# Reworked tail of the AdaLN-FFN kernel: final RMS root, last projection tiles, read-out and store

A Trainium2 kernel in raw Bass, reviewed for correctness before it was run.

## The reference

~~~python
import numpy as np
import jax
import jax.numpy as jnp
def _softmax(x, axis=-1):
    return jax.nn.softmax(x, axis=axis)
def _gelu(x):
    return jax.nn.gelu(x, approximate=True)
def _silu(x):
    return jax.nn.silu(x)
def _sigmoid(x):
    return jax.nn.sigmoid(x)
def _layernorm(x, axis=-1, eps=1e-05):
    m = jnp.mean(x, axis=axis, keepdims=True)
    v = jnp.var(x, axis=axis, keepdims=True)
    return (x - m) / jnp.sqrt(v + eps)
def _scatter_add(tgt, idx, src, axis=0):
    return tgt.at[idx].add(src)
def _segment_sum(src, seg, n):
    return jax.ops.segment_sum(src, seg, n)
kernel_name = 'mk_adaln_ffn_d1_seqx_r4_b4e9ee'
def setup_inputs(seed: int=0):
    np.random.seed(seed)
    _w = jnp.asarray
    def _rec_inputs():
        import jax
        import jax.numpy as jnp
        _rk = jax.random.key(seed)
        x = -8.015e-05 + 0.9999 * jax.random.normal(jax.random.fold_in(_rk, 1), (32, 64, 512), jnp.float32)
        _lenS = 64 - jax.random.randint(jax.random.fold_in(_rk, 7), (32,), 0, max(1, 64 // 4) + 1, jnp.int32)
        _lenS2 = 64 - jax.random.randint(jax.random.fold_in(_rk, 8), (32,), 0, max(1, 64 // 4) + 1, jnp.int32)
        cond_1024 = 0.00191187 + 0.999416 * jax.random.normal(jax.random.fold_in(_rk, 11), (32, 256), jnp.float32)
        return (x, cond_1024)
    x, cond_1024 = _rec_inputs()
    def _L0_cond_setup():
        import jax, jax.numpy as jnp
        import numpy as np
        B, N, V_DIM, Q_DIM = (64, 100, 512, 256)
        key = jax.random.key(seed)
        k1, k2, k3, k4 = jax.random.split(key, 4)
        v = jax.random.normal(k1, (B, N, V_DIM), dtype=jnp.float32)
        q = jax.random.normal(k2, (B, Q_DIM), dtype=jnp.float32)
        W3 = jax.random.normal(k3, (Q_DIM, V_DIM), dtype=jnp.float32) * (1.0 / np.sqrt(Q_DIM))
        b3 = jnp.zeros((V_DIM,), dtype=jnp.float32)
        W2 = jax.random.normal(k4, (V_DIM, V_DIM), dtype=jnp.float32) * (1.0 / np.sqrt(V_DIM))
        b2 = jnp.zeros((V_DIM,), dtype=jnp.float32)
        return {'v': v, 'q': q, 'W3': W3, 'b3': b3, 'W2': W2, 'b2': b2}
    _L0_cond_all = _L0_cond_setup()
    _L0_cond_in = {k: v for k, v in _L0_cond_all.items() if k in ('W3', 'b3', 'W2', 'b2')}
    del _L0_cond_all
    def _L0_ffn_setup():
        import jax, jax.numpy as jnp
        import numpy as np
        DIM = 512
        HIDDEN = 2048
        GROUP = 64
        def _ternary_weight(w, group_size):
            wb = w.astype(jnp.bfloat16)
            wg = wb.reshape(-1, group_size)
            scale = jnp.clip(jnp.mean(jnp.abs(wg), axis=-1, keepdims=True), 1e-08, None)
            q = jnp.clip(jnp.round(wg / scale), -1.0, 1.0)
            qs = (q * scale).reshape(w.shape).astype(w.dtype)
            return w + jax.lax.stop_gradient(qs - w)
        def _rms_norm(x):
            eps = jnp.asarray(jnp.finfo(x.dtype).eps, x.dtype)
            ms = jnp.mean(jnp.square(x), axis=-1, keepdims=True)
            return x * jax.lax.rsqrt(ms + eps)
        key = jax.random.key(seed)
        k_x, k_fc, k_proj = jax.random.split(key, 3)
        x = jax.random.normal(k_x, (4, 1024, DIM), dtype=jnp.float32)
        W_fc = jax.random.normal(k_fc, (HIDDEN, DIM), dtype=jnp.float32) / np.sqrt(DIM)
        W_proj = jax.random.normal(k_proj, (DIM, HIDDEN), dtype=jnp.float32) / np.sqrt(HIDDEN)
        return {'x': x, 'W_fc': W_fc, 'W_proj': W_proj}
    _L0_ffn_all = _L0_ffn_setup()
    _L0_ffn_in = {k: v for k, v in _L0_ffn_all.items() if k in ('W_fc', 'W_proj')}
    del _L0_ffn_all
    return {'x': x, 'cond_1024': cond_1024, 'L0_cond_W3': _L0_cond_in['W3'], 'L0_cond_b3': _L0_cond_in['b3'], 'L0_cond_W2': _L0_cond_in['W2'], 'L0_cond_b2': _L0_cond_in['b2'], 'L0_ffn_W_fc': _L0_ffn_in['W_fc'], 'L0_ffn_W_proj': _L0_ffn_in['W_proj']}
def reference(x, cond_1024, L0_cond_W3, L0_cond_b3, L0_cond_W2, L0_cond_b2, L0_ffn_W_fc, L0_ffn_W_proj):
    import jax
    import jax.numpy as jnp
    def _L0_cond_ref(v, q, W3, b3, W2, b2):
        import jax, jax.numpy as jnp
        import numpy as np
        B, N, V_DIM, Q_DIM = (64, 100, 512, 256)
        q_emb = jax.nn.relu(q @ W3 + b3)
        n = v.shape[1]
        v_sum = jnp.sum(v, axis=1, keepdims=True)
        x = (n * v + v_sum) * q_emb[:, None, :]
        return jax.nn.relu(x @ W2 + b2)
    def _L0_ffn_ref(x, W_fc, W_proj):
        import jax, jax.numpy as jnp
        import numpy as np
        DIM = 512
        HIDDEN = 2048
        GROUP = 64
        def _ternary_weight(w, group_size):
            wb = w.astype(jnp.bfloat16)
            wg = wb.reshape(-1, group_size)
            scale = jnp.clip(jnp.mean(jnp.abs(wg), axis=-1, keepdims=True), 1e-08, None)
            q = jnp.clip(jnp.round(wg / scale), -1.0, 1.0)
            qs = (q * scale).reshape(w.shape).astype(w.dtype)
            return w + jax.lax.stop_gradient(qs - w)
        def _rms_norm(x):
            eps = jnp.asarray(jnp.finfo(x.dtype).eps, x.dtype)
            ms = jnp.mean(jnp.square(x), axis=-1, keepdims=True)
            return x * jax.lax.rsqrt(ms + eps)
        w1 = _ternary_weight(W_fc, GROUP)
        h = jnp.einsum('bsd,hd->bsh', x, w1)
        h = jnp.square(jax.nn.relu(h))
        hn = _rms_norm(h)
        w2 = _ternary_weight(W_proj, GROUP)
        return jnp.einsum('bsh,dh->bsd', hn, w2)
    x = x + _L0_ffn_ref(_L0_cond_ref(x, cond_1024, L0_cond_W3, L0_cond_b3, L0_cond_W2, L0_cond_b2), L0_ffn_W_fc, L0_ffn_W_proj)
    return x
_drawn_inputs = setup_inputs
def setup_inputs(seed=0):
    import zlib
    import numpy as np
    out = dict(_drawn_inputs(seed))
    spreads = {'L0_cond_b3': (0.0, 0.1), 'L0_cond_b2': (0.0, 0.1)}
    factors = {}
    for name, (base, spread) in spreads.items():
        noise = np.random.default_rng([zlib.crc32(name.encode()), seed]).standard_normal(out[name].shape)
        drawn = base * np.exp(spread * noise) if base else spread * noise
        out[name] = jnp.asarray(drawn.astype(out[name].dtype))
    for name, factor in factors.items():
        out[name] = (out[name] * factor).astype(out[name].dtype)
    return out
~~~

## The kernel before

This version passed the check below.

~~~python
from contextlib import ExitStack
import concourse.bass as bass
from concourse import mybir
ALU = mybir.AluOpType
ACT = mybir.ActivationFunctionType
AX = mybir.AxisListType
F32 = mybir.dt.float32
F32R = mybir.dt.float32r
BF16 = mybir.dt.bfloat16
P = 128
BANK = 512
TERN_GROUP = 64
MIN_SCALE = 1e-8
RMS_EPS = 2.0 ** -23
RAW_RING = 3
READ_RING = 3
RING = 2
ACC_RING = 3
SQ_RING = 2
AHEAD = 2
QUAD = 32
WARM_UP = 7
def wait(engine, semaphore, count):
    if count > 0:
        engine.wait_ge(semaphore, count)
def adaln_ffn(
    nc: bass.Bass,
    x: bass.AP,
    cond: bass.AP,
    w_q: bass.AP,
    b_q: bass.AP,
    w_v: bass.AP,
    b_v: bass.AP,
    w_fc: bass.AP,
    w_proj: bass.AP,
    out: bass.AP,
):
    BATCHES, N, D = x.shape
    Q = cond.shape[1]
    H = w_fc.shape[0]
    GROUPS = BATCHES * N // BANK
    TT = BANK // P
    KD = D // P
    KQ = Q // P
    HJ = H // P
    GB = BANK // N
    SG = 2 * BANK // TERN_GROUP
    UNITS = GROUPS * KD
    TILES = GROUPS * HJ
    assert D == BANK and GROUPS == 4 and TT == 4 and KD == 4
    STRETCHES = [(0, 0, HJ // 2), (1, 0, HJ), (0, HJ // 2, HJ), (2, 0, HJ), (3, 0, HJ)]
    TILE_AT = [(r, g, j) for r, (g, first, end) in enumerate(STRETCHES) for j in range(first, end)]
    START = [sum(end - first for _, first, end in STRETCHES[:r]) for r in range(len(STRETCHES) + 1)]
    def opens(v):
        return v in START
    def closes(v):
        return v + 1 in START
    def fc_pair(a):
        return w_fc[2 * a * P:2 * (a + 1) * P, :].rearrange("(i p) d -> p i d", p=P), 2 * a
    def proj_pair(c, a):
        return (w_proj[2 * a * P:2 * (a + 1) * P, c * BANK:(c + 1) * BANK].rearrange("(i p) h -> p i h", p=P),
                HJ + KD * c + 2 * a)
    PAIRS = []
    for c in range(HJ // TT):
        PAIRS += [fc_pair(2 * c), fc_pair(2 * c + 1), proj_pair(c, 0), proj_pair(c, 1)]
    def ready_pairs(at):
        return [first for _, first in PAIRS].index(at // 2 * 2) + 1
    STEP_AT_UNIT = {0: 0, 2: 1, 3: 2, 7: 3, 9: 4, 11: 5, 12: 6, 14: 7}
    STEP_AT_TILE = {1: 8, 3: 9, 5: 10, 10: 11, 12: 12, 14: 13, 16: 14, 18: 15}
    SUMS_OF_UNIT = [[[], [], [0, 1, 2, 3], []], [[0], [1], [2, 3], []], [[0], [1], [2, 3], []]]
    def sums_by_vector(g, k):
        return g > 0
    def added_before(g, k):
        return len([1 for a in range(g + 1) for b in range(KD if a < g else k) if sums_by_vector(a, b)])
    def scaled_before(g, k):
        return KD * g + k - added_before(g, k)
    KEEP_AT_TILE = {19: 14, 20: 15}
    x_rows = x.rearrange("b n d -> (b n) d").rearrange("(g t p) d -> g p t d", p=P, t=TT)
    out_rows = out.rearrange("b n d -> (b n) d").rearrange("(g t p) d -> g t p d", p=P, t=TT)
    with ExitStack() as ctx:
        def sb(name, shape, dt):
            return ctx.enter_context(nc.sbuf_tensor(name, shape, dt))
        def psum(name, shape, dt):
            return ctx.enter_context(nc.psum_tensor(name, shape, dt))
        def sem(name):
            return ctx.enter_context(nc.semaphore(name))
        w_t = sb("w_t", [P, 2 * HJ, BANK], F32R)
        h0_hi = sb("h0_hi", [P, KD, GROUPS * BANK], F32R)
        h0_lo = sb("h0_lo", [P, KD, GROUPS * BANK], F32R)
        x1_t = sb("x1_t", [P, RING, KD, BANK], F32)
        x_sb = sb("x_sb", [P, TT, D], F32)
        wv_sb = sb("wv_sb", [P, KD, D], F32)
        with nc.sbuf_tensor("x_odd", [P, TT, D], F32) as x_odd:
            pass
        y_hi = sb("y_hi", [P, RING, BANK], F32R)
        y_lo = sb("y_lo", [P, RING, BANK], F32R)
        raw = sb("raw", [P, RAW_RING, 2 * BANK], F32)
        w_abs = sb("w_abs", [P, READ_RING, 2 * BANK], BF16)
        w_sign = sb("w_sign", [P, READ_RING, 2 * BANK], BF16)
        w_scale = sb("w_scale", [P, RING, 2 * BANK], BF16)
        w_tern = sb("w_tern", [P, RING, 2 * BANK], BF16)
        w_turned = sb("w_turned", [P, 2 * TT, P], BF16)
        h0_f = sb("h0_f", [P, RING, BANK], F32)
        sum_mat = sb("sum_mat", [P, P], F32)
        ident_f = sb("ident_f", [P, P], F32)
        q_t = sb("q_t", [P, KD, BATCHES], F32)
        ones = sb("ones", [P, 1], F32)
        bq_t = sb("bq_t", [P, KD], F32)
        bv_t = sb("bv_t", [P, KD], F32)
        abs_sum = sb("abs_sum", [P, SG], F32)
        scale = sb("scale", [P, RING, SG], BF16)
        mean_sq = sb("mean_sq", [P, TT], F32)
        root = sb("root", [P, TT], F32)
        rstd = sb("rstd", [P, TT], F32)
        batch_sum = sb("batch_sum", [P, GB], F32)
        wq_sb = x1_t[:, 1, 0:KQ, :]
        cond_sb = h0_f[0:BATCHES, 0, 0:Q]
        cond_t = h0_f[:, 1, 0:KQ * BATCHES].rearrange("p (k b) -> p k b", k=KQ)
        x_of = [x_sb, x_odd]
        x_res = x_sb
        rstd0 = h0_f[:, 0, 0:TT]
        rsq = h0_f[:, 0, TT:2 * TT]
        half = h0_f[:, 0, 2 * TT:3 * TT]
        quad_mat = h0_f[:, 1, 0:P]
        part_sq = h0_f[:, 0, P:P + BANK // QUAD]
        partial = x1_t[:, 0]
        relu_y = x1_t[:, 1, 0:RING, :]
        y = x1_t[:, 1, RING:2 * RING, :]
        y_sq = wv_sb[:, 0:SQ_RING, :]
        sq_acc = wv_sb[:, SQ_RING:SQ_RING + 2, :]
        zeros = nc.const_aps.tensor(0.0, [P, P], F32)
        ps_out = psum("ps_out", [P, TT, BANK], F32)
        ps_acc = psum("ps_acc", [P, ACC_RING, BANK], F32)
        ps_x = psum("ps_x", [P, BANK], F32)
        ps_sq = ps_x[:, 0:BANK // QUAD]
        ident_ready = sem("ident_ready")
        consts_ready = sem("consts_ready")
        quad_made = sem("quad_made")
        cleared = sem("cleared")
        cond_loaded = sem("cond_loaded")
        wq_loaded = sem("wq_loaded")
        bq_loaded = sem("bq_loaded")
        bv_loaded = sem("bv_loaded")
        wv_loaded = [sem(f"wv_loaded{i}") for i in range(KD)]
        x0_loaded = [sem(f"x0_loaded{t}") for t in range(TT)]
        x_loaded = [sem(f"x_loaded{i}") for i in range(2)]
        res_loaded = sem("res_loaded")
        raw_loaded = [sem(f"raw_loaded{i}") for i in range(RAW_RING)]
        condt_done = sem("condt_done")
        condt_ready = sem("condt_ready")
        q_done = sem("q_done")
        q_ready = sem("q_ready")
        xt_done = sem("xt_done")
        summed = sem("summed")
        x1_ready = sem("x1_ready")
        x1_added = sem("x1_added")
        x1_scaled = sem("x1_scaled")
        h0_done = sem("h0_done")
        h0_relued = sem("h0_relued")
        h0_hi_done = sem("h0_hi_done")
        h0_split = sem("h0_split")
        abs_ready = sem("abs_ready")
        sign_ready = sem("sign_ready")
        sum_ready = sem("sum_ready")
        scale_ready = sem("scale_ready")
        spread_ready = sem("spread_ready")
        masked = sem("masked")
        picked = sem("picked")
        tern_ready = sem("tern_ready")
        turned = sem("turned")
        wt_ready = sem("wt_ready")
        hid_done = sem("hid_done")
        relued = sem("relued")
        y_ready = sem("y_ready")
        sq_ready = sem("sq_ready")
        sq_added = sem("sq_added")
        hi_done = sem("hi_done")
        split = sem("split")
        projected = sem("projected")
        tile_summed = sem("tile_summed")
        sq_summed = sem("sq_summed")
        part_summed = sem("part_summed")
        mean_ready = sem("mean_ready")
        root_ready = sem("root_ready")
        newton = sem("newton")
        rstd_ready = sem("rstd_ready")
        finished = sem("finished")
        merged = sem("merged")
        stored = sem("stored")
        block = ctx.enter_context(nc.Block())
        def projected_at(v):
            r, g, j = TILE_AT[v]
            return (tile_summed, TT * (r + 1)) if closes(v) else (projected, v + 1 - r)
        def x1_made(g, k):
            return (x1_scaled, added_before(g, k) + 1) if sums_by_vector(g, k) else (x1_ready, scaled_before(g, k) + 1)
        def x_read(g, k):
            return (x1_added, added_before(g, k) + 1) if sums_by_vector(g, k) else (x1_ready, scaled_before(g, k) + 1)
        def add_squares(engine, v):
            r, g, j = TILE_AT[v]
            acc = sq_acc[:, g % 2, :]
            engine.wait_ge(sq_ready, v + 1)
            if j == 1:
                if g > 1:
                    engine.wait_ge(part_summed, 4 - g)
                engine.tensor_tensor(acc, y_sq[:, (v - 1) % SQ_RING, :], y_sq[:, v % SQ_RING, :], ALU.add
                                     ).then_inc(sq_added, 2)
            else:
                engine.wait_ge(sq_added, v)
                engine.tensor_tensor(acc, acc, y_sq[:, v % SQ_RING, :], ALU.add).then_inc(sq_added, 1)
        @block.sync
        def _(sp):
            def load_pair(i):
                wait(sp, sign_ready, i - RAW_RING + 1)
                sp.dma_start(raw[:, i % RAW_RING, :].rearrange("p (i w) -> p i w", i=2), PAIRS[i][0]
                             ).then_inc(raw_loaded[i % RAW_RING], 16)
            def turn_pair(i):
                sp.wait_ge(tern_ready, i + 1)
                wait(sp, wt_ready, i)
                sp.dma_start_transpose(out=w_turned[:], in_=w_tern[:, i % RING, :]).then_inc(turned, 16)
            def load_wv(i):
                cols = slice(i * P, (i + 1) * P)
                sp.dma_start(wv_sb[:, :, cols], w_v[:, cols].rearrange("(k p) d -> p k d", p=P)
                             ).then_inc(wv_loaded[i], 16)
            def load_x(g):
                wait(sp, xt_done, KD * (g - 1))
                sp.dma_start(x_of[g % 2][:], x_rows[g]).then_inc(x_loaded[g % 2], 16)
            def load_res(n):
                if n == 0:
                    sp.wait_ge(xt_done, KD * (GROUPS - 1))
                else:
                    sp.wait_ge(stored, 16 * TT * n)
                sp.dma_start(x_res[:], x_rows[STRETCHES[n + 1][0]]).then_inc(res_loaded, 16)
            for t in range(TT):
                sp.dma_start(x_sb[:, t, :], x_rows[0, :, t, :]).then_inc(x0_loaded[t], 16)
            load_wv(0)
            load_pair(0)
            load_wv(1)
            load_pair(1)
            load_wv(2)
            load_pair(2)
            load_x(1)
            load_wv(3)
            load_pair(3)
            for i in range(len(PAIRS)):
                if i + RAW_RING + 1 < len(PAIRS):
                    load_pair(i + RAW_RING + 1)
                turn_pair(i)
                if i == 0:
                    load_x(2)
                if i == 1:
                    load_x(3)
                if i == 7:
                    load_res(0)
            for n in range(GROUPS):
                for t in range(TT):
                    if n == 1:
                        sp.wait_ge(merged, t + 1)
                    else:
                        sp.wait_ge(finished, TT * (n + 1) + t + 1)
                    sp.dma_start(out_rows[STRETCHES[n + 1][0], t], x_res[:, t, :]).then_inc(stored, 16)
                if n + 1 < GROUPS:
                    load_res(n + 1)
            sp.wait_ge(stored, 16 * TT * GROUPS)
        @block.tensor
        def _(pe):
            def sum_x_block(g, t, k):
                return pe.matmul(ps_out[:, k, t * P:(t + 1) * P], x_of[g % 2][:, t, k * P:(k + 1) * P], sum_mat[:],
                                 start=True, stop=True)
            def turn_x(g, k):
                pe.wait_ge(x_loaded[g % 2], 16 * ((g + 1) // 2))
                pe.wait_ge(*x_read(g - 1, k))
                for t in range(TT):
                    if sums_by_vector(g, k):
                        last = pe.transpose(ps_out[:, k, t * P:(t + 1) * P], x_of[g % 2][:, t, k * P:(k + 1) * P], ident_f[:])
                    else:
                        last = sum_x_block(g, t, k)
                last.then_inc(xt_done, 1)
            def make_h0(u):
                g, m = u // KD, u % KD
                if g == 0:
                    pe.wait_ge(wv_loaded[m], 16)
                wait(pe, h0_relued, u - ACC_RING + 1)
                for k in range(KD):
                    if m == 0:
                        pe.wait_ge(*x1_made(g, k))
                    last = pe.matmul(ps_acc[:, u % ACC_RING, :], wv_sb[:, k, m * P:(m + 1) * P], x1_t[:, g % RING, k, :],
                                     start=(k == 0), stop=(k == KD - 1))
                last.then_inc(h0_done, 1)
            def hidden(v):
                r, g, j = TILE_AT[v]
                if v < ACC_RING:
                    pe.wait_ge(h0_relued, UNITS + v - ACC_RING + 1)
                else:
                    pe.wait_ge(relued, v - ACC_RING + 1)
                if v < 2 * HJ and g == j // (HJ // 2) and j % 2 == 0:
                    pe.wait_ge(wt_ready, ready_pairs(j))
                if opens(v):
                    pe.wait_ge(h0_split, KD * (g + 1))
                for k in range(KD):
                    for part in (h0_hi, h0_lo):
                        last = pe.matmul(ps_acc[:, (UNITS + v) % ACC_RING, :], w_t[:, j, k * P:(k + 1) * P],
                                         part[:, k, g * BANK:(g + 1) * BANK],
                                         start=(k == 0 and part is h0_hi), stop=(k == KD - 1 and part is h0_lo))
                last.then_inc(hid_done, 1)
            def project_tile(v, t):
                r, g, j = TILE_AT[v]
                w = w_t[:, HJ + j, :]
                if opens(v):
                    wait(pe, finished, TT * (r - 1) + t + 1)
                for part in (y_hi, y_lo):
                    last = pe.matmul(ps_out[:, t, :], part[:, v % RING, t * P:(t + 1) * P], w,
                                     start=(opens(v) and part is y_hi), stop=(closes(v) and part is y_lo))
                if closes(v):
                    last.then_inc(tile_summed, 1)
                return last
            def project(v):
                r, g, j = TILE_AT[v]
                if v < 2 * HJ and g == j // (HJ // 2) and j % TT == 0:
                    pe.wait_ge(wt_ready, ready_pairs(HJ + KD * (j // TT) + 2))
                pe.wait_ge(split, v + 1)
                for t in range(TT):
                    last = project_tile(v, t)
                if not closes(v):
                    last.then_inc(projected, 1)
            def project_last_two():
                pe.wait_ge(split, TILES - 1)
                project_tile(TILES - 2, 0)
                project_tile(TILES - 2, 1)
                pe.wait_ge(split, TILES)
                project_tile(TILES - 1, 0)
                project_tile(TILES - 1, 1)
                for t in range(2, TT):
                    project_tile(TILES - 2, t)
                    project_tile(TILES - 1, t)
            def sum_squares(r):
                if r == GROUPS:
                    acc = sq_acc[:, STRETCHES[r][0] % 2, :]
                    pe.wait_ge(sq_added, START[r + 1])
                    for t in range(TT):
                        last = pe.matmul(ps_sq[:, t:t + 1], acc[:, t * P:(t + 1) * P], ones[:], start=True, stop=True)
                    last.then_inc(sq_summed, 1)
                    return
                pe.wait_ge(quad_made, 2 * P // QUAD)
                pe.wait_ge(part_summed, r)
                pe.matmul(ps_sq, quad_mat, part_sq[:], start=True, stop=True).then_inc(sq_summed, 1)
            for i in range(WARM_UP):
                pe.matmul(ps_acc[:, 1, 0:P], zeros, zeros, start=True, stop=True)
            pe.wait_ge(ident_ready, 1)
            pe.wait_ge(cond_loaded, 16)
            for k in range(KQ):
                last = pe.transpose(ps_acc[:, 0, k * BATCHES:(k + 1) * BATCHES], cond_sb[:, k * P:(k + 1) * P],
                                    ident_f[0:BATCHES, 0:BATCHES])
            last.then_inc(condt_done, 1)
            pe.wait_ge(consts_ready, 1)
            for t in range(TT):
                if t == TT // 2:
                    pe.wait_ge(condt_ready, 1)
                    pe.wait_ge(wq_loaded, 16)
                    for m in range(KD):
                        for k in range(KQ):
                            last = pe.matmul(ps_x[:, m * BATCHES:(m + 1) * BATCHES], wq_sb[:, k, m * P:(m + 1) * P],
                                             cond_t[:, k, :], start=(k == 0), stop=(k == KQ - 1))
                    last.then_inc(q_done, 1)
                pe.wait_ge(x0_loaded[t], 16)
                for k in range(KD):
                    last = sum_x_block(0, t, k)
                    if t == TT - 1:
                        last.then_inc(xt_done, 1)
            for u in range(UNITS):
                g, m = u // KD, u % KD
                if g + 1 < GROUPS:
                    for k in SUMS_OF_UNIT[g][m]:
                        turn_x(g + 1, k)
                make_h0(u)
            for v in range(AHEAD):
                hidden(v)
            for v in range(TILES - 4):
                hidden(v + AHEAD)
                r = TILE_AT[v][0]
                if closes(v) and r > 0:
                    sum_squares(r)
                project(v)
            hidden(TILES - 2)
            hidden(TILES - 1)
            project(TILES - 4)
            project(TILES - 3)
            sum_squares(GROUPS)
            project_last_two()
        @block.vector
        def _(dve):
            def grouped(a):
                return a.rearrange("p (s w) -> p s w", w=TERN_GROUP)
            def sum_pair(i):
                dve.wait_ge(abs_ready, i + 1)
                wait(dve, scale_ready, i)
                dve.tensor_reduce(abs_sum[:], grouped(w_abs[:, i % READ_RING, :]), AX.X, ALU.add).then_inc(sum_ready, 1)
                dve.wait_ge(sum_ready, i + 1)
                wait(dve, spread_ready, i - RING + 1)
                dve.tensor_scalar(scale[:, i % RING, :], abs_sum[:], 0.5 / TERN_GROUP, MIN_SCALE,
                                  ALU.mult, ALU.max).then_inc(scale_ready, 1)
            def ternary_pair(i):
                mask = w_abs[:, i % READ_RING, :]
                dve.wait_ge(spread_ready, i + 1)
                dve.tensor_tensor(mask, mask, w_scale[:, i % RING, :], ALU.is_gt).then_inc(masked, 1)
                dve.wait_ge(masked, i + 1)
                dve.wait_ge(sign_ready, i + 1)
                dve.tensor_tensor(mask, mask, w_sign[:, i % READ_RING, :], ALU.mult).then_inc(picked, 1)
                dve.wait_ge(picked, i + 1)
                wait(dve, turned, 16 * (i - RING + 1))
                dve.tensor_tensor(w_tern[:, i % RING, :], mask, w_scale[:, i % RING, :], ALU.mult).then_inc(tern_ready, 1)
            def step(i):
                if i + 1 < len(PAIRS):
                    sum_pair(i + 1)
                ternary_pair(i)
            def scale_x(g, k):
                dve.wait_ge(xt_done, KD * g + k + 1)
                wait(dve, h0_done, KD * (g - 1))
                x1 = x1_t[:, g % RING, k, :].rearrange("p (b n) -> p b n", n=N)
                src = ps_out[:, k, :].rearrange("p (b n) -> p b n", n=N)
                if sums_by_vector(g, k):
                    at = added_before(g, k)
                    wait(dve, x1_added, at)
                    dve.tensor_reduce(batch_sum[:], src, AX.X, ALU.add).then_inc(summed, 1)
                    dve.wait_ge(summed, at + 1)
                    dve.scalar_tensor_tensor(out=x1, in0=src, scalar=float(N),
                                             in1=batch_sum[:].rearrange("p (b o) -> p b o", o=1).to_broadcast([P, GB, N]),
                                             op0=ALU.mult, op1=ALU.add).then_inc(x1_added, 1)
                    return
                dve.tensor_tensor(x1, src,
                                  q_t[:, k, g * GB:(g + 1) * GB].rearrange("p (b o) -> p b o", o=1).to_broadcast([P, GB, N]),
                                  ALU.mult).then_inc(x1_ready, 1)
            def round_h0(u):
                g, m = u // KD, u % KD
                dve.wait_ge(h0_relued, u + 1)
                dve.tensor_copy(h0_hi[:, m, g * BANK:(g + 1) * BANK], h0_f[:, u % RING, :]).then_inc(h0_hi_done, 1)
            def split_y(v):
                dve.wait_ge(y_ready, v + 1)
                if v >= RING:
                    dve.wait_ge(*projected_at(v - RING))
                dve.tensor_copy(y_hi[:, v % RING, :], y[:, v % RING, :]).then_inc(hi_done, 1)
                dve.wait_ge(hi_done, v + 1)
                dve.tensor_tensor(y_lo[:, v % RING, :], y[:, v % RING, :], y_hi[:, v % RING, :], ALU.subtract).then_inc(split, 1)
            def sum_parts(r):
                acc = sq_acc[:, STRETCHES[r][0] % 2, :]
                dve.wait_ge(sq_added, START[r + 1])
                wait(dve, sq_summed, r - 1)
                dve.tensor_reduce(part_sq[:], acc.rearrange("p (j b) -> p j b", b=QUAD), AX.X, ALU.add,
                                  apply_transpose=True).then_inc(part_summed, 1)
            def inverse_root(r):
                dve.wait_ge(sq_summed, r)
                if r == GROUPS:
                    dve.tensor_scalar(mean_sq[:], ps_sq[:, 0:TT], 1.0 / H, RMS_EPS, ALU.mult, ALU.add).then_inc(mean_ready, P // QUAD)
                for q in range(P // QUAD if r < GROUPS else 0):
                    rows = slice(q * QUAD, (q + 1) * QUAD)
                    dve.tensor_scalar(mean_sq[rows, :], ps_sq[rows, :].rearrange("p (t q) -> p q t", q=P // QUAD)[:, q, :],
                                      1.0 / H, RMS_EPS, ALU.mult, ALU.add).then_inc(mean_ready, 1)
                dve.wait_ge(root_ready, r)
                dve.reciprocal(rstd0[:], root[:]).then_inc(newton, 1)
                dve.wait_ge(newton, 3 * r - 2)
                dve.tensor_tensor(rsq[:], rstd0[:], rstd0[:], ALU.mult).then_inc(newton, 1)
                dve.wait_ge(newton, 3 * r - 1)
                dve.scalar_tensor_tensor(out=half[:], in0=mean_sq[:], scalar=-0.5, in1=rsq[:], op0=ALU.mult,
                                         op1=ALU.mult).then_inc(newton, 1)
                dve.wait_ge(newton, 3 * r)
                dve.scalar_tensor_tensor(out=rstd[:], in0=half[:], scalar=1.5, in1=rstd0[:], op0=ALU.add,
                                         op1=ALU.mult).then_inc(rstd_ready, 1)
            def set_aside():
                for t in range(TT):
                    dve.wait_ge(tile_summed, t + 1)
                    dve.tensor_copy(partial[:, t, :], ps_out[:, t, :]).then_inc(finished, 1)
            def merge(r):
                for t in range(TT):
                    dve.wait_ge(finished, t + 1)
                    dve.wait_ge(tile_summed, TT * r + t + 1)
                    dve.tensor_tensor(partial[:, t, :], ps_out[:, t, :], partial[:, t, :], ALU.add).then_inc(finished, 1)
            def add_residual(r):
                dve.wait_ge(rstd_ready, r)
                dve.wait_ge(res_loaded, 16 * r)
                dve.wait_ge(finished, TT * (r + 1))
                for t in range(TT):
                    dve.scalar_tensor_tensor(out=x_res[:, t, :], in0=partial[:, t, :], scalar=rstd[:, t:t + 1],
                                             in1=x_res[:, t, :], op0=ALU.mult, op1=ALU.add).then_inc(merged, 1)
            def finish(r):
                dve.wait_ge(rstd_ready, r)
                dve.wait_ge(res_loaded, 16 * r)
                for t in range(TT):
                    dve.wait_ge(tile_summed, TT * r + t + 1)
                    dve.scalar_tensor_tensor(out=x_res[:, t, :], in0=ps_out[:, t, :], scalar=rstd[:, t:t + 1],
                                             in1=x_res[:, t, :], op0=ALU.mult, op1=ALU.add).then_inc(finished, 1)
            def read_out(r):
                if r == 0:
                    set_aside()
                elif STRETCHES[r][0] == 0:
                    merge(r)
                else:
                    inverse_root(r)
                    finish(r)
            dve.wait_ge(condt_done, 1)
            dve.tensor_copy(cond_t, ps_acc[:, 0, 0:KQ * BATCHES].rearrange("p (k b) -> p k b", k=KQ)).then_inc(condt_ready, 1)
            for k in range(KD):
                dve.wait_ge(q_ready, k + 1)
                scale_x(0, k)
            sum_pair(0)
            for u in range(UNITS):
                g, m = u // KD, u % KD
                if u > 0:
                    round_h0(u - 1)
                if g + 1 < GROUPS:
                    for k in SUMS_OF_UNIT[g][m]:
                        scale_x(g + 1, k)
                if u in STEP_AT_UNIT:
                    step(STEP_AT_UNIT[u])
            round_h0(UNITS - 1)
            for v in range(TILES):
                r = TILE_AT[v][0]
                after_opening = r > 0 and v == START[r] + AHEAD - 1
                if after_opening:
                    read_out(r - 1)
                if v == TILES - 2:
                    add_squares(dve, TILES - 1)
                split_y(v)
                if after_opening and r > 1 and STRETCHES[r - 1][0] == 0:
                    inverse_root(r - 1)
                    add_residual(r - 1)
                if closes(v) and 0 < r < GROUPS:
                    sum_parts(r)
                if v in STEP_AT_TILE:
                    step(STEP_AT_TILE[v])
            read_out(GROUPS)
        @block.scalar
        def _(act):
            def read_pair(i):
                act.wait_ge(raw_loaded[i % RAW_RING], 16 * (i // RAW_RING + 1))
                wait(act, tern_ready, i - READ_RING + 1)
                act.activation(w_abs[:, i % READ_RING, :], raw[:, i % RAW_RING, :], ACT.Abs, scale=2.0).then_inc(abs_ready, 1)
                act.activation(w_sign[:, i % READ_RING, :], raw[:, i % RAW_RING, :], ACT.Sign).then_inc(sign_ready, 1)
            def spread_pair(i):
                act.wait_ge(scale_ready, i + 1)
                wait(act, tern_ready, i - RING + 1)
                act.activation(w_scale[:, i % RING, :].rearrange("p (s w) -> p s w", w=TERN_GROUP),
                               scale[:, i % RING, :].rearrange("p (s o) -> p s o", o=1).to_broadcast([P, SG, TERN_GROUP]),
                               ACT.Copy).then_inc(spread_ready, 1)
            def keep_pair(i):
                at = PAIRS[i][1]
                act.wait_ge(turned, 16 * (i + 1))
                if at < HJ:
                    act.activation(w_t[:, at:at + 2, :].rearrange("p i w -> p (i w)"),
                                   w_turned[:].rearrange("p b w -> p (b w)"), ACT.Copy).then_inc(wt_ready, 1)
                else:
                    c, first = (at - HJ) // KD, (at - HJ) % KD * P
                    act.activation(w_t[:, HJ + TT * c:HJ + TT * (c + 1), first:first + 2 * P].rearrange("p j (i w) -> p i j w", i=2),
                                   w_turned[:].rearrange("p (i j) w -> p i j w", i=2), ACT.Copy).then_inc(wt_ready, 1)
            def step(i):
                if i > 1:
                    keep_pair(i - 2)
                if i + 2 < len(PAIRS):
                    read_pair(i + 2)
                if i + 1 < len(PAIRS):
                    spread_pair(i + 1)
            def relu_h0(u):
                m = u % KD
                act.wait_ge(h0_done, u + 1)
                wait(act, h0_split, u - RING + 1)
                act.activation(h0_f[:, u % RING, :], ps_acc[:, u % ACC_RING, :], ACT.Relu, bias=bv_t[:, m:m + 1]
                               ).then_inc(h0_relued, 1)
            def hidden_tile(v):
                act.wait_ge(hid_done, v + 1)
                act.activation(relu_y[:, v % RING, :], ps_acc[:, (UNITS + v) % ACC_RING, :], ACT.Relu).then_inc(relued, 1)
                act.wait_ge(relued, v + 1)
                wait(act, split, v - RING + 1)
                act.activation(y[:, v % RING, :], relu_y[:, v % RING, :], ACT.Square).then_inc(y_ready, 1)
                act.wait_ge(y_ready, v + 1)
                wait(act, sq_added, v - SQ_RING + 1)
                act.activation(y_sq[:, v % SQ_RING, :], y[:, v % RING, :], ACT.Square).then_inc(sq_ready, 1)
            def take_root(r):
                act.wait_ge(mean_ready, P // QUAD * r)
                act.activation(root[:], mean_sq[:], ACT.Sqrt).then_inc(root_ready, 1)
            act.dma_start(cond_sb, cond).then_inc(cond_loaded, 16)
            act.dma_start(wq_sb[:], w_q.rearrange("(k p) d -> p k d", p=P)).then_inc(wq_loaded, 16)
            act.dma_start(bq_t[:], b_q.rearrange("(m p) -> p m", p=P), allow_slow_non_contiguous=True).then_inc(bq_loaded, 16)
            act.dma_start(bv_t[:], b_v.rearrange("(m p) -> p m", p=P), allow_slow_non_contiguous=True).then_inc(bv_loaded, 16)
            act.wait_ge(consts_ready, 1)
            act.activation(root[:, 0:1], ones[:], ACT.Sqrt)
            act.wait_ge(bq_loaded, 16)
            act.wait_ge(q_done, 1)
            for m in range(KD):
                act.activation(q_t[:, m, :], ps_x[:, m * BATCHES:(m + 1) * BATCHES], ACT.Relu,
                               bias=bq_t[:, m:m + 1]).then_inc(q_ready, 1)
            read_pair(0)
            read_pair(1)
            spread_pair(0)
            act.wait_ge(bv_loaded, 16)
            for u in range(UNITS):
                if u > 0:
                    relu_h0(u - 1)
                if u in STEP_AT_UNIT:
                    step(STEP_AT_UNIT[u])
            relu_h0(UNITS - 1)
            for v in range(TILES):
                r = TILE_AT[v][0]
                after_opening = r > 1 and v == START[r] + AHEAD - 1
                halved = r > 1 and STRETCHES[r - 1][0] == 0
                if after_opening and not halved:
                    take_root(r - 1)
                hidden_tile(v)
                if after_opening and halved:
                    take_root(r - 1)
                if v in STEP_AT_TILE:
                    step(STEP_AT_TILE[v])
                if v in KEEP_AT_TILE:
                    keep_pair(KEEP_AT_TILE[v])
            take_root(GROUPS)
        @block.gpsimd
        def _(pool):
            def rest_of_h0(u):
                g, m = u // KD, u % KD
                cols = slice(g * BANK, (g + 1) * BANK)
                pool.wait_ge(h0_hi_done, u + 1)
                pool.tensor_tensor(h0_lo[:, m, cols], h0_f[:, u % RING, :], h0_hi[:, m, cols], ALU.subtract).then_inc(h0_split, 1)
            def times_q(g, k):
                pool.wait_ge(x1_added, added_before(g, k) + 1)
                x1 = x1_t[:, g % RING, k, :].rearrange("p (b n) -> p b n", n=N)
                pool.tensor_tensor(x1, x1, q_t[:, k, g * GB:(g + 1) * GB].rearrange("p (b o) -> p b o", o=1)
                                   .to_broadcast([P, GB, N]), ALU.mult).then_inc(x1_scaled, 1)
            pool.memset(ident_f[:], 0.0).then_inc(cleared, 1)
            pool.wait_ge(cleared, 1)
            pool.affine_select(out=ident_f[:], in_=ident_f[:], compare_op=ALU.not_equal, fill=1.0, base=0,
                               pattern=[[-1, P]], channel_multiplier=1).then_inc(ident_ready, 1)
            pool.memset(sum_mat[:], 0.0).then_inc(cleared, 1)
            pool.memset(ones[:], 1.0).then_inc(cleared, 1)
            pool.wait_ge(cleared, 3)
            for b in range(P // N):
                pool.memset(sum_mat[b * N:(b + 1) * N, b * N:(b + 1) * N], 1.0).then_inc(cleared, 1)
            pool.wait_ge(cleared, 3 + P // N)
            pool.affine_select(out=sum_mat[:], in_=sum_mat[:], compare_op=ALU.not_equal, fill=float(N + 1), base=0,
                               pattern=[[-1, P]], channel_multiplier=1).then_inc(consts_ready, 1)
            for u in range(UNITS):
                if u > 0:
                    rest_of_h0(u - 1)
                g, m = u // KD, u % KD
                if g + 1 < GROUPS:
                    for k in SUMS_OF_UNIT[g][m]:
                        if sums_by_vector(g + 1, k):
                            times_q(g + 1, k)
            rest_of_h0(UNITS - 1)
            pool.wait_ge(h0_split, UNITS)
            pool.memset(quad_mat, 0.0).then_inc(quad_made, 1)
            for r in range(2 * P // QUAD - 1):
                pool.wait_ge(quad_made, r + 1)
                pool.affine_select(out=quad_mat, in_=quad_mat, compare_op=ALU.not_equal, fill=1.0,
                                   base=QUAD * (r + 1) - P, pattern=[[-1, P]], channel_multiplier=1).then_inc(quad_made, 1)
            for v in range(TILES - 1):
                if TILE_AT[v][2] > 0:
                    if v < TILES - 2:
                        pool.wait_ge(split, v + 1)
                    add_squares(pool, v)
_INS = ['x', 'cond_1024', 'L0_cond_W3', 'L0_cond_b3', 'L0_cond_W2', 'L0_cond_b2', 'L0_ffn_W_fc', 'L0_ffn_W_proj']
_OUTS = [((32, 64, 512), 'float32')]
def kernel(**inputs):
    import numpy as _np
    import concourse.bacc as _bacc
    from concourse import mybir as _mybir
    from concourse.bass_utils import run_bass_kernel_spmd as _run
    nc = _bacc.Bacc("TRN2", target_bir_lowering=False, num_devices=1)
    arrays, args = {}, []
    for name in _INS:
        a = _np.ascontiguousarray(inputs[name])
        arrays[f"in_{name}_dram"] = a
        args.append(nc.dram_tensor(f"in_{name}_dram", a.shape, _mybir.dt.from_np(a.dtype), kind="ExternalInput").ap())
    for i, (shape, dtype) in enumerate(_OUTS):
        dt = _mybir.dt.from_np(_np.dtype(dtype))
        args.append(nc.dram_tensor(f"out_{i}_dram", shape, dt, kind="ExternalOutput").ap())
    adaln_ffn(nc, *args)
    r = _run(nc, [arrays], core_ids=[0])
    return r.results[0]["out_0_dram"]
~~~

## The change

The change shortens the serial chain after the last hidden tile. ScalarE takes the last square root straight from the PSUM sums, with scale `1.0 / H` and an epsilon bias that GpSimd prepares in a dead column of `bv_t`, while VectorE forms `mean_sq` for the Newton step. The last 128-token output tile is projected, normalised and stored in two column halves, so that the read-out and store of the first half overlap the matmuls of the second.

~~~diff
--- before.py
+++ after.py
@@ -119,8 +119,9 @@
         x_of = [x_sb, x_odd]
         x_res = x_sb
         rstd0 = h0_f[:, 0, 0:TT]
         rsq = h0_f[:, 0, TT:2 * TT]
+        eps = bv_t[:, 0:1]
         half = h0_f[:, 0, 2 * TT:3 * TT]
         quad_mat = h0_f[:, 1, 0:P]
         part_sq = h0_f[:, 0, P:P + BANK // QUAD]
         partial = x1_t[:, 0]
@@ -135,8 +136,9 @@
         ps_sq = ps_x[:, 0:BANK // QUAD]
         ident_ready = sem("ident_ready")
         consts_ready = sem("consts_ready")
         quad_made = sem("quad_made")
+        eps_ready = sem("eps_ready")
         cleared = sem("cleared")
         cond_loaded = sem("cond_loaded")
         wq_loaded = sem("wq_loaded")
         bq_loaded = sem("bq_loaded")
@@ -256,12 +258,16 @@
                     if n == 1:
                         sp.wait_ge(merged, t + 1)
                     else:
                         sp.wait_ge(finished, TT * (n + 1) + t + 1)
-                    sp.dma_start(out_rows[STRETCHES[n + 1][0], t], x_res[:, t, :]).then_inc(stored, 16)
+                    cols = slice(0, BANK // 2 if n == GROUPS - 1 and t == TT - 1 else BANK)
+                    sp.dma_start(out_rows[STRETCHES[n + 1][0], t][:, cols], x_res[:, t, cols]).then_inc(stored, 16)
                 if n + 1 < GROUPS:
                     load_res(n + 1)
-            sp.wait_ge(stored, 16 * TT * GROUPS)
+            sp.wait_ge(finished, TT * (GROUPS + 1) + 1)
+            sp.dma_start(out_rows[STRETCHES[GROUPS][0], TT - 1][:, BANK // 2:BANK], x_res[:, TT - 1, BANK // 2:BANK]
+                         ).then_inc(stored, 16)
+            sp.wait_ge(stored, 16 * (TT * GROUPS + 1))
         @block.tensor
         def _(pe):
             def sum_x_block(g, t, k):
                 return pe.matmul(ps_out[:, k, t * P:(t + 1) * P], x_of[g % 2][:, t, k * P:(k + 1) * P], sum_mat[:],
@@ -328,11 +334,19 @@
                 project_tile(TILES - 2, 1)
                 pe.wait_ge(split, TILES)
                 project_tile(TILES - 1, 0)
                 project_tile(TILES - 1, 1)
-                for t in range(2, TT):
-                    project_tile(TILES - 2, t)
-                    project_tile(TILES - 1, t)
+                project_tile(TILES - 2, 2)
+                project_tile(TILES - 1, 2)
+                t = TT - 1
+                for half in range(2):
+                    cols = slice(half * BANK // 2, (half + 1) * BANK // 2)
+                    for v in (TILES - 2, TILES - 1):
+                        for part in (y_hi, y_lo):
+                            last = pe.matmul(ps_out[:, t, cols], part[:, v % RING, t * P:(t + 1) * P],
+                                             w_t[:, HJ + TILE_AT[v][2], cols],
+                                             start=False, stop=(v == TILES - 1 and part is y_lo))
+                    last.then_inc(tile_summed, 1)
             def sum_squares(r):
                 if r == GROUPS:
                     acc = sq_acc[:, STRETCHES[r][0] % 2, :]
                     pe.wait_ge(sq_added, START[r + 1])
@@ -453,8 +467,9 @@
                 for q in range(P // QUAD if r < GROUPS else 0):
                     rows = slice(q * QUAD, (q + 1) * QUAD)
                     dve.tensor_scalar(mean_sq[rows, :], ps_sq[rows, :].rearrange("p (t q) -> p q t", q=P // QUAD)[:, q, :],
                                       1.0 / H, RMS_EPS, ALU.mult, ALU.add).then_inc(mean_ready, 1)
+                dve.wait_ge(mean_ready, P // QUAD * r)
                 dve.wait_ge(root_ready, r)
                 dve.reciprocal(rstd0[:], root[:]).then_inc(newton, 1)
                 dve.wait_ge(newton, 3 * r - 2)
                 dve.tensor_tensor(rsq[:], rstd0[:], rstd0[:], ALU.mult).then_inc(newton, 1)
@@ -482,12 +497,15 @@
                                              in1=x_res[:, t, :], op0=ALU.mult, op1=ALU.add).then_inc(merged, 1)
             def finish(r):
                 dve.wait_ge(rstd_ready, r)
                 dve.wait_ge(res_loaded, 16 * r)
-                for t in range(TT):
-                    dve.wait_ge(tile_summed, TT * r + t + 1)
-                    dve.scalar_tensor_tensor(out=x_res[:, t, :], in0=ps_out[:, t, :], scalar=rstd[:, t:t + 1],
-                                             in1=x_res[:, t, :], op0=ALU.mult, op1=ALU.add).then_inc(finished, 1)
+                pieces = [(t, slice(0, BANK)) for t in range(TT)]
+                if r == GROUPS:
+                    pieces[TT - 1:] = [(TT - 1, slice(0, BANK // 2)), (TT - 1, slice(BANK // 2, BANK))]
+                for i, (t, cols) in enumerate(pieces):
+                    dve.wait_ge(tile_summed, TT * r + i + 1)
+                    dve.scalar_tensor_tensor(out=x_res[:, t, cols], in0=ps_out[:, t, cols], scalar=rstd[:, t:t + 1],
+                                             in1=x_res[:, t, cols], op0=ALU.mult, op1=ALU.add).then_inc(finished, 1)
             def read_out(r):
                 if r == 0:
                     set_aside()
                 elif STRETCHES[r][0] == 0:
@@ -572,8 +590,13 @@
                 act.wait_ge(y_ready, v + 1)
                 wait(act, sq_added, v - SQ_RING + 1)
                 act.activation(y_sq[:, v % SQ_RING, :], y[:, v % RING, :], ACT.Square).then_inc(sq_ready, 1)
             def take_root(r):
+                if r == GROUPS:
+                    act.wait_ge(eps_ready, 1)
+                    act.wait_ge(sq_summed, r)
+                    act.activation(root[:], ps_sq[:, 0:TT], ACT.Sqrt, bias=eps[:], scale=1.0 / H).then_inc(root_ready, 1)
+                    return
                 act.wait_ge(mean_ready, P // QUAD * r)
                 act.activation(root[:], mean_sq[:], ACT.Sqrt).then_inc(root_ready, 1)
             act.dma_start(cond_sb, cond).then_inc(cond_loaded, 16)
             act.dma_start(wq_sb[:], w_q.rearrange("(k p) d -> p k d", p=P)).then_inc(wq_loaded, 16)
@@ -643,8 +666,9 @@
                         if sums_by_vector(g + 1, k):
                             times_q(g + 1, k)
             rest_of_h0(UNITS - 1)
             pool.wait_ge(h0_split, UNITS)
+            pool.memset(eps, RMS_EPS).then_inc(eps_ready, 1)
             pool.memset(quad_mat, 0.0).then_inc(quad_made, 1)
             for r in range(2 * P // QUAD - 1):
                 pool.wait_ge(quad_made, r + 1)
                 pool.affine_select(out=quad_mat, in_=quad_mat, compare_op=ALU.not_equal, fill=1.0,
~~~

## The check

The check is the build for the chip, then a run in the instruction-level simulator with its race detector on. The run must end, and the outputs must be finite and agree with the reference within bounds. The ways it can end:

A. it passes
B. a data race: two accesses to the same memory (SBUF, PSUM or DRAM) that nothing orders, a PSUM bank conflict among them
C. a semaphore race: a wait that different increments can meet, or an increment or clear that is not ordered with a wait and can change what the wait sees
D. deadlock or hang: instructions wait on each other for ever, whether the build finds the cycle, the simulator stops, or the run times out
E. NaN or inf turns up in an output or on the way
F. wrong values: finite, but they differ from the reference by more than the check allows
G. a read of memory that was never written or still holds another tile's data, or an access out of bounds
H. the build refuses the kernel: no space, an operand or instruction that the hardware rules do not allow, or a check of the builder such as low-precision accumulation
I. the chip stops the program with an error

## The review, before the run

**Least trusted: the halves of `ps_out[:, 3, :]`.** `ps_out` is `[P, TT, BANK]` in fp32, so each `t` is exactly one 2 KiB bank, and columns 0:256 and 256:512 of `t = 3` share a bank on all four quadrants.

- In `project_last_two`, half 0 issues four matmuls and then `last.then_inc(tile_summed, 1)`, which raises the count to 20 (16 from r = 0..3, three whole tiles, one half).
- PE goes straight on to half 1 and writes columns 256:512 with no wait.
- In `finish(4)`, VectorE passes `dve.wait_ge(tile_summed, TT * r + i + 1)` at i = 3, which is 20, and reads columns 0:256.
- Only the second piece waits for 21. Nothing orders the first read against the half-1 writes.

The bytes are disjoint but the bank is not. The Trainium skill's "PSUM — Partial Sum Buffer" says that a TensorE write and a VectorE access to one bank and quadrant collide even at disjoint columns, and that waits must guard the bank. Half 1 is four 256-column matmuls, so an overlap is possible.

**Second doubtful place: `ps_sq`.** For r = 4, ScalarE now runs `act.wait_ge(sq_summed, r)` and reads `ps_sq[:, 0:TT]`. VectorE runs `dve.wait_ge(sq_summed, r)` and reads the same columns for `mean_sq`. One PE increment releases both, with no edge between them. The same page counts two reads by different engines as a collision. A detector that ignores read against read would miss this one, but not the PE write above.

The old code kept to the bank rule: one `q_done` after all four `m`, `xt_done` only when a bank was complete, and `finished` before a bank was reopened. Nothing in it shows that unordered sharing of a bank is tolerated.

**Checked and found safe**
- `mean_sq`: `root_ready` no longer implies it, but the new `dve.wait_ge(mean_ready, P // QUAD * r)` covers it. The count is 4 per round, 16 at r = 4.
- `root`, write after read: `reciprocal` of r = 3 completes through `newton` before VectorE's last `add_squares`. PE waits `sq_added` 64 before raising `sq_summed` to 4, and ScalarE follows that.
- `eps` over `bv_t[:, 0:1]`: the memset follows `pool.wait_ge(h0_split, UNITS)`, so every biased `relu_h0` is done. ScalarE waits `eps_ready`.
- `tile_summed`: 16 + 3 + 2 = 21, and `finish(4)` waits 17 to 21.
- `finished`: 4 each from rounds 0 to 3 and 5 from round 4 make 21. The first-half store waits 20 and the last store waits 21.
- `stored`: 17 DMAs, and the final wait is 16 × 17. Earlier `load_res` waits see only the DMAs already counted.
- `x_res`: the first-half DMA reads columns 0:256 while VectorE writes 256:512. These are disjoint SBUF bytes.
- Accumulation: on the chip, `start=False` adds onto the bank opened at `START[4]`. Each half gets hi and lo of tiles 62 and 63 once, with the right `w_t` columns.
- `half` and `cols` inside `project_last_two` are locals and do not disturb the outer `half` buffer.
- Deadlock: `sum_squares(GROUPS)` precedes `project_last_two` as before, and its inputs do not depend on the new waits of the last round; the new `mean_ready` waits of the earlier rounds are met by VectorE's own earlier instructions.
- Numerics: sqrt(sum/H + eps) is the same quantity as before, followed by the same Newton step.
- Build: operand forms match existing ones (bias column, memset on a view, sliced DRAM rows).

A remaining question is whether the detector works by bank, and the PSUM rule says it should.

Chances: A 17%, B 76%, C 1%, D 1%, E 1%, F 1%, G 1%, H 1%, I 1%.

Forecast: B

## The result

The version failed with a data race.

~~~text
PsumBankConflict: PSUM bank conflict (core 0): DVE READ(ps_x) and the earlier Activation READ(ps_x) both use PSUM bank 7, partitions 0-31, and nothing orders them: the earlier instruction is Activation instruction #285 and engine DVE is only synchronized with Activation instructions through #284. Two engines may not access one 2048-byte PSUM bank within the same 32-partition quadrant at the same time, reads included and whether or not their bytes overlap (here partitions 0-127 on Activation and 0-127 on DVE): the bank is one single-ported RAM per partition and the hardware does not arbitrate. On trn2 the NEFF runs to completion and NRT reports TRAINIUM_NC_ERROR_TYPE_PSUM_COLLISION (NRT_EXEC_COMPLETED_WITH_ERR, code 1004), a colliding read can return corrupted data and a colliding Activation or DVE write is mostly dropped; measured for every pairing of a PE write, an Activation read or write and a DVE read or write in one block, clean across quadrants and across banks. Order the two with a semaphore wait, or put them on different banks. (neuron-cc's scheduler fences such pairs, in a pass concourse does not run; Tile serializes the accesses to each PSUM bank.)
Prior Instruction I-3091 : ACT Activation wait:S[sq_summed]>=4 out=[dt.float32@root_set:[[4, 128], [1, 4]]] in=[dt.float32@ps_x_set:[[512, 128], [1, 4]], dt.float32@bv_t_set:[[4, 128], [1, 1]], 0.00048828125, 0] func=ActivationFunctionType.Sqrt  update:S[root_ready]++1
Current Instruction I-2353 : DVE TensorScalarPtr out=[dt.float32@mean_sq_set:[[4, 128], [1, 4]]] in=[dt.float32@ps_x_set:[[512, 128], [1, 4]], 0.00048828125, 0.00000011920928955078125] op0=AluOpType.mult reverse0=False op1=AluOpType.add reverse1=False apply_transpose=False is_tensor_scalar_addr=False is_scalar_tensor_tensor=False is_tensor_tensor_scan=False negate_second_output=False  update:S[mean_ready]+=4
~~~

## The repair

A later version passed the same check. Against the failing version:

~~~diff
--- before.py
+++ after.py
@@ -74,6 +74,7 @@
         return len([1 for a in range(g + 1) for b in range(KD if a < g else k) if sums_by_vector(a, b)])
     def scaled_before(g, k):
         return KD * g + k - added_before(g, k)
+    LAST_ROWS = [(1, 1), (2, 3), (3, 4)]
     KEEP_AT_TILE = {19: 14, 20: 15}
     x_rows = x.rearrange("b n d -> (b n) d").rearrange("(g t p) d -> g p t d", p=P, t=TT)
     out_rows = out.rearrange("b n d -> (b n) d").rearrange("(g t p) d -> g t p d", p=P, t=TT)
@@ -120,11 +121,11 @@
         x_res = x_sb
         rstd0 = h0_f[:, 0, 0:TT]
         rsq = h0_f[:, 0, TT:2 * TT]
-        eps = bv_t[:, 0:1]
         half = h0_f[:, 0, 2 * TT:3 * TT]
         quad_mat = h0_f[:, 1, 0:P]
         part_sq = h0_f[:, 0, P:P + BANK // QUAD]
         partial = x1_t[:, 0]
+        row_0 = x1_t[:, 1, 0, :]
         relu_y = x1_t[:, 1, 0:RING, :]
         y = x1_t[:, 1, RING:2 * RING, :]
         y_sq = wv_sb[:, 0:SQ_RING, :]
@@ -137,7 +138,6 @@
         ident_ready = sem("ident_ready")
         consts_ready = sem("consts_ready")
         quad_made = sem("quad_made")
-        eps_ready = sem("eps_ready")
         cleared = sem("cleared")
         cond_loaded = sem("cond_loaded")
         wq_loaded = sem("wq_loaded")
@@ -187,6 +187,8 @@
         newton = sem("newton")
         rstd_ready = sem("rstd_ready")
         finished = sem("finished")
+        row_scaled = sem("row_scaled")
+        row_added = sem("row_added")
         merged = sem("merged")
         stored = sem("stored")
         block = ctx.enter_context(nc.Block())
@@ -253,20 +255,18 @@
                     load_x(3)
                 if i == 7:
                     load_res(0)
-            for n in range(GROUPS):
+            for n in range(GROUPS - 1):
                 for t in range(TT):
                     if n == 1:
                         sp.wait_ge(merged, t + 1)
                     else:
                         sp.wait_ge(finished, TT * (n + 1) + t + 1)
-                    cols = slice(0, BANK // 2 if n == GROUPS - 1 and t == TT - 1 else BANK)
-                    sp.dma_start(out_rows[STRETCHES[n + 1][0], t][:, cols], x_res[:, t, cols]).then_inc(stored, 16)
-                if n + 1 < GROUPS:
-                    load_res(n + 1)
-            sp.wait_ge(finished, TT * (GROUPS + 1) + 1)
-            sp.dma_start(out_rows[STRETCHES[GROUPS][0], TT - 1][:, BANK // 2:BANK], x_res[:, TT - 1, BANK // 2:BANK]
-                         ).then_inc(stored, 16)
-            sp.wait_ge(stored, 16 * (TT * GROUPS + 1))
+                    sp.dma_start(out_rows[STRETCHES[n + 1][0], t], x_res[:, t, :]).then_inc(stored, 16)
+                load_res(n + 1)
+            for i, (t, _) in enumerate(LAST_ROWS):
+                sp.wait_ge(finished, TT * GROUPS + i + 1)
+                sp.dma_start(out_rows[STRETCHES[GROUPS][0], t], x_res[:, t, :]).then_inc(stored, 16)
+            sp.wait_ge(stored, 16 * (TT * (GROUPS - 1) + 1 + len(LAST_ROWS)))
         @block.tensor
         def _(pe):
             def sum_x_block(g, t, k):
@@ -330,22 +330,14 @@
                     last.then_inc(projected, 1)
             def project_last_two():
                 pe.wait_ge(split, TILES - 1)
-                project_tile(TILES - 2, 0)
-                project_tile(TILES - 2, 1)
+                for t in range(TT - 1):
+                    project_tile(TILES - 2, t)
                 pe.wait_ge(split, TILES)
+                project_tile(TILES - 1, 1)
                 project_tile(TILES - 1, 0)
-                project_tile(TILES - 1, 1)
-                project_tile(TILES - 2, 2)
                 project_tile(TILES - 1, 2)
-                t = TT - 1
-                for half in range(2):
-                    cols = slice(half * BANK // 2, (half + 1) * BANK // 2)
-                    for v in (TILES - 2, TILES - 1):
-                        for part in (y_hi, y_lo):
-                            last = pe.matmul(ps_out[:, t, cols], part[:, v % RING, t * P:(t + 1) * P],
-                                             w_t[:, HJ + TILE_AT[v][2], cols],
-                                             start=False, stop=(v == TILES - 1 and part is y_lo))
-                    last.then_inc(tile_summed, 1)
+                project_tile(TILES - 2, 3)
+                project_tile(TILES - 1, 3)
             def sum_squares(r):
                 if r == GROUPS:
                     acc = sq_acc[:, STRETCHES[r][0] % 2, :]
@@ -468,7 +460,6 @@
                     rows = slice(q * QUAD, (q + 1) * QUAD)
                     dve.tensor_scalar(mean_sq[rows, :], ps_sq[rows, :].rearrange("p (t q) -> p q t", q=P // QUAD)[:, q, :],
                                       1.0 / H, RMS_EPS, ALU.mult, ALU.add).then_inc(mean_ready, 1)
-                dve.wait_ge(mean_ready, P // QUAD * r)
                 dve.wait_ge(root_ready, r)
                 dve.reciprocal(rstd0[:], root[:]).then_inc(newton, 1)
                 dve.wait_ge(newton, 3 * r - 2)
@@ -498,13 +489,11 @@
             def finish(r):
                 dve.wait_ge(rstd_ready, r)
                 dve.wait_ge(res_loaded, 16 * r)
-                pieces = [(t, slice(0, BANK)) for t in range(TT)]
-                if r == GROUPS:
-                    pieces[TT - 1:] = [(TT - 1, slice(0, BANK // 2)), (TT - 1, slice(BANK // 2, BANK))]
-                for i, (t, cols) in enumerate(pieces):
-                    dve.wait_ge(tile_summed, TT * r + i + 1)
-                    dve.scalar_tensor_tensor(out=x_res[:, t, cols], in0=ps_out[:, t, cols], scalar=rstd[:, t:t + 1],
-                                             in1=x_res[:, t, cols], op0=ALU.mult, op1=ALU.add).then_inc(finished, 1)
+                rows = [(t, t + 1) for t in range(TT)] if r < GROUPS else LAST_ROWS
+                for t, rows_summed in rows:
+                    dve.wait_ge(tile_summed, TT * r + rows_summed)
+                    dve.scalar_tensor_tensor(out=x_res[:, t, :], in0=ps_out[:, t, :], scalar=rstd[:, t:t + 1],
+                                             in1=x_res[:, t, :], op0=ALU.mult, op1=ALU.add).then_inc(finished, 1)
             def read_out(r):
                 if r == 0:
                     set_aside()
@@ -591,11 +580,6 @@
                 wait(act, sq_added, v - SQ_RING + 1)
                 act.activation(y_sq[:, v % SQ_RING, :], y[:, v % RING, :], ACT.Square).then_inc(sq_ready, 1)
             def take_root(r):
-                if r == GROUPS:
-                    act.wait_ge(eps_ready, 1)
-                    act.wait_ge(sq_summed, r)
-                    act.activation(root[:], ps_sq[:, 0:TT], ACT.Sqrt, bias=eps[:], scale=1.0 / H).then_inc(root_ready, 1)
-                    return
                 act.wait_ge(mean_ready, P // QUAD * r)
                 act.activation(root[:], mean_sq[:], ACT.Sqrt).then_inc(root_ready, 1)
             act.dma_start(cond_sb, cond).then_inc(cond_loaded, 16)
@@ -633,6 +617,11 @@
                 if v in KEEP_AT_TILE:
                     keep_pair(KEEP_AT_TILE[v])
             take_root(GROUPS)
+            act.wait_ge(rstd_ready, GROUPS)
+            act.wait_ge(tile_summed, TT * GROUPS + 2)
+            act.activation(row_0, ps_out[:, 0, :], ACT.Copy, scale=rstd[:, 0:1]).then_inc(row_scaled, 1)
+            act.wait_ge(row_added, 1)
+            act.dma_start(out_rows[STRETCHES[GROUPS][0], 0], x_res[:, 0, :]).then_inc(stored, 16)
         @block.gpsimd
         def _(pool):
             def rest_of_h0(u):
@@ -667,7 +656,6 @@
                             times_q(g + 1, k)
             rest_of_h0(UNITS - 1)
             pool.wait_ge(h0_split, UNITS)
-            pool.memset(eps, RMS_EPS).then_inc(eps_ready, 1)
             pool.memset(quad_mat, 0.0).then_inc(quad_made, 1)
             for r in range(2 * P // QUAD - 1):
                 pool.wait_ge(quad_made, r + 1)
@@ -678,6 +666,9 @@
                     if v < TILES - 2:
                         pool.wait_ge(split, v + 1)
                     add_squares(pool, v)
+            pool.wait_ge(res_loaded, 16 * GROUPS)
+            pool.wait_ge(row_scaled, 1)
+            pool.tensor_tensor(x_res[:, 0, :], x_res[:, 0, :], row_0, ALU.add).then_inc(row_added, 1)
 _INS = ['x', 'cond_1024', 'L0_cond_W3', 'L0_cond_b3', 'L0_cond_W2', 'L0_cond_b2', 'L0_ffn_W_fc', 'L0_ffn_W_proj']
 _OUTS = [((32, 64, 512), 'float32')]
 def kernel(**inputs):
~~~

## Which parts matter

Each of these was run through the same check:

- only the part of the repair at lines 333 to 471 (from `project_tile(TILES - 2, 0)`) of the failing version: failed with a data race, as before

## Why

**The fault.** `ps_sq` is a view of `ps_x`. The PSUM tensors are declared as `ps_out` (four banks), `ps_acc` (three) and `ps_x` (one), so `ps_x` is bank 7, the bank the tool names.

In the last round two engines read that bank. In `take_root(GROUPS)` ScalarE runs:

`act.wait_ge(sq_summed, r)`
`act.activation(root[:], ps_sq[:, 0:TT], ACT.Sqrt, bias=eps[:], scale=1.0 / H)`

In `inverse_root(GROUPS)` VectorE runs `dve.wait_ge(sq_summed, r)`, then `dve.tensor_scalar(mean_sq[:], ps_sq[:, 0:TT], 1.0 / H, RMS_EPS, ...)`.

Both waits ask for 4. One PE increment, from `sum_squares(GROUPS)`, releases both engines. That orders each read after PE's write but does not order the reads against each other.

The other waits do not order the two reads. VectorE's waits on `mean_ready` and `root_ready` stand after its own PSUM read. ScalarE's `eps_ready` wait concerns GpSimd.

The two printed instructions match. The prior one has `wait:S[sq_summed]>=4`, reads `ps_x` and updates `root_ready`. The current one reads the same four columns and adds 4 to `mean_ready`, which is `P // QUAD`.

Before the change only VectorE read `ps_sq`. ScalarE waited for `mean_ready` and took the root of `mean_sq` in SBUF. The move to PSUM removed that edge along with the extra step.

**The repair.** The lines that remove the reported conflict delete the `if r == GROUPS:` branch from `take_root`. ScalarE again waits for `mean_ready` 16 and reads `mean_sq`, so it no longer touches bank 7 there. This is a cure: the second reader is gone.

Removing `eps`, its memset and `eps_ready` is clean-up. Removing `dve.wait_ge(mean_ready, P // QUAD * r)` goes with that deletion, because `root_ready` then implies `mean_ready` again.

The repair also drops the half-bank split. PE no longer writes columns 256:512 of `ps_out[:, 3, :]` while VectorE, released by `tile_summed` 20, may read columns 0:256. By the rule in the message this pair is also unordered on one bank, but no run above reports it. `LAST_ROWS`, `row_0`, `row_scaled` and `row_added` are a new way to shorten the tail. They give row 0 to ScalarE and GpSimd, and each `ps_out` bank then has one reading engine in the last round. They have nothing to do with the reported conflict.

**The part run.** Lines 333 to 471 cover the un-split, reordered projection and the removed `mean_ready` wait. That part alone still failed with a data race. It leaves ScalarE's PSUM read in place, so the bank 7 conflict is still there. The message of that run is not printed. The part also sums row 1 before row 0 and stops `tile_summed` at 20, while the unchanged `finish` reads row 0 at 17 and waits for 21, and the `mean_sq` read has lost its explicit wait. Which race the run reported is therefore inferred.

**Not settled.** Deleting only the `take_root` branch removes the reported pair (not run). Whether the check would then stop at the split bank is open. Putting ScalarE's PSUM read behind `mean_ready` would order the two reads but give up the overlap (not run).

## On a chip

It can do harm on a chip: the Trainium skill's PSUM page reports that overlapping ScalarE and VectorE reads of one bank and quadrant raise `PSUM_COLLISION` and mostly return wrong data, and the tool message agrees. Here both reads are only four columns wide, so the harm depends on whether they meet in time, which nothing shown measures. A corrupted `root` or `mean_sq` would spoil `rstd` for the last group.

## The review in hindsight

The forecast was right, and the reported pair is written out in the review: "One PE increment releases both, with no edge between them." Comparing the two `sq_summed` waits is what found the pair.

The ranking was the flaw. The review put the split `ps_out` bank first and hedged on this pair: "A detector that ignores read against read would miss this one". The page it cited counts reads against reads as collisions, and nothing shown suggested that the detector ignores them.

Code order also pointed the other way. `read_out(GROUPS)` calls `inverse_root` before `finish`, so VectorE reaches the `ps_sq` read before its last-round reads of the split bank. The split-bank suspicion is neither confirmed nor refuted by the run.

The trace of `mean_sq` was sound: the new `mean_ready` wait does cover VectorE's later use. That wait protects the SBUF tile and leaves the PSUM bank unordered, and the review kept the two apart.

## What to carry to other kernels

When a change gives a PSUM tensor a second reading engine, look for an edge between the two readers. A shared wait on the producer orders each of them only after the write. Two unordered reads by different engines count as a conflict when they share a bank and a 32-partition quadrant. When a hop through SBUF is cut out to save time, list what its semaphore ordered besides the data it carried.
